# A change to a kernel

A Trainium2 kernel in Tile for eight cores. Each change is traced through the code before it is run; then its result is given, and at the end why.

## The reference

~~~python
import numpy as np
import jax
import jax.numpy as jnp
def _softmax(x, axis=-1):
    return jax.nn.softmax(x, axis=axis)
def _gelu(x):
    return jax.nn.gelu(x, approximate=True)
def _silu(x):
    return jax.nn.silu(x)
def _sigmoid(x):
    return jax.nn.sigmoid(x)
def _layernorm(x, axis=-1, eps=1e-5):
    m = jnp.mean(x, axis=axis, keepdims=True)
    v = jnp.var(x, axis=axis, keepdims=True)
    return (x - m) / jnp.sqrt(v + eps)
def _scatter_add(tgt, idx, src, axis=0):
    return tgt.at[idx].add(src)
def _segment_sum(src, seg, n):
    return jax.ops.segment_sum(src, seg, n)
kernel_name = 'mk_rec_standalone_d1_rec_18f4fe'
def setup_float32(seed: int = 0):
    np.random.seed(seed)
    _w = jnp.asarray
    def _rec_inputs():
        import jax
        import jax.numpy as jnp
        _rk = jax.random.key(0)
        r_inputs = 7.22013e-05 + 1.00017 * jax.random.normal(jax.random.fold_in(_rk, 1), (4096, 32, 64), jnp.float32)
        return r_inputs
    r_inputs = _rec_inputs()
    def _L0_rec_setup():
        import jax, jax.numpy as jnp
        import numpy as np
        key = jax.random.key(0)
        k1, k2 = jax.random.split(key)
        B, F, D = (4096, 32, 64)
        P = F * (F - 1) // 2
        inputs = jax.random.normal(k1, (B, F, D), dtype=jnp.float32)
        W = jax.random.normal(k2, (P, D, D), dtype=jnp.float32) * 0.05
        return {'inputs': inputs, 'W': W}
    _L0_rec_all = _L0_rec_setup()
    _L0_rec_in = {k: v for k, v in _L0_rec_all.items() if k in ('W', )}
    del _L0_rec_all
    return {
        "r_inputs": r_inputs,
        "L0_rec_W": _L0_rec_in["W"],
    }
def reference_float32(r_inputs, L0_rec_W):
    import jax
    import jax.numpy as jnp
    def _L0_rec_ref(inputs, W):
        import jax, jax.numpy as jnp
        import numpy as np
        F = inputs.shape[1]
        idx_i, idx_j = np.triu_indices(F, k=1)
        vi = inputs[:, idx_i, :]
        vj = inputs[:, idx_j, :]
        vidots = jnp.einsum('bpd,pde->bpe', vi, W)
        return vidots * vj
    y = _L0_rec_ref(r_inputs, L0_rec_W)
    return y
def setup_inputs():
    return {k: jnp.asarray(v).astype(jnp.bfloat16) for k, v in setup_float32(0).items()}
def reference(**inputs):
    out = reference_float32(**{k: v.astype(jnp.float32) for k, v in inputs.items()})
    return jax.tree.map(lambda v: v.astype(jnp.bfloat16), out)
~~~

## The kernel

This version passes the check below.

~~~python
from concourse import mybir, masks
import concourse.bass as bass
from concourse.libnrt import PhysicalAddress
from concourse.replica_groups import get_dma_mask_from_physical, logical_to_physical_core_id
Pool = mybir.EngineType.Pool
ORDERED = {mybir.EngineType.PE, mybir.EngineType.DVE, mybir.EngineType.Activation, mybir.EngineType.SP}
MULT = mybir.AluOpType.mult
F, D, NP = 32, 64, 496
GROUP = 1024
NG = 4
CMAX = 32 * D
P0 = 20
I0 = 24
NT = F - I0
def input_shard_spec():
    return {}
def pair_off(i):
    return sum(F - 1 - q for q in range(i))
def w_off(i):
    return sum(F - 1 - q for q in range(i % 2, i, 2))
def segments(c0, c1):
    out = []
    for i in range(F - 1):
        a, b = pair_off(i) * D, pair_off(i + 1) * D
        lo, hi = max(a, c0), min(b, c1)
        if lo < hi:
            out.append((i, lo, hi))
    return out
def chunk_list(g):
    sizes = [P0] + [32] * 14 if g == 0 else [32] * 15 + [16]
    assert sum(sizes) * D == (pair_off(I0) * D if g == 0 else NP * D)
    res, p = [], 0
    for s in sizes:
        res.append((p * D, (p + s) * D))
        p += s
    return res
def kernel(tc, ins, outs):
    nc = tc.nc
    dt = mybir.dt.bfloat16
    f32 = mybir.dt.float32
    x = ins["r_inputs"][:, :, :].rearrange("b f d -> b (f d)")
    w = ins["L0_rec_W"]
    out = outs[0][:, :, :].rearrange("b q e -> b (q e)")
    with (
        tc.sbuf_pool(name="const", bufs=1) as cpool,
        tc.sbuf_pool(name="xp", bufs=2) as xpool,
        tc.sbuf_pool(name="xt", bufs=1) as xtpool,
        tc.sbuf_pool(name="st", bufs=2) as spool,
        tc.sbuf_pool(name="rb", bufs=3) as rpool,
        tc.psum_pool(name="ps", bufs=3) as ppool,
        tc.psum_pool(name="pt", bufs=2) as tpool,
    ):
        ident = cpool.tile([128, 128], dt, name="ident")
        masks.make_identity(nc, ident[:])
        wsb = cpool.tile([128, 256 * D], dt, name="wsb")
        xs0 = xpool.tile([128, 3, F * D], dt, name="xs")
        xbuf = {0: xs0}
        xflat = xs0[:].rearrange("p s c -> p (s c)")
        xlocal = [xflat[:, (4 + b) * NT * D:(5 + b) * NT * D] for b in range(8)]
        def load_w(i, q0=0, q1=None, eng=nc.sync):
            n = (F - 1 - i if q1 is None else q1) - q0
            po = pair_off(i) + q0
            wo = w_off(i) + q0
            dst = wsb[(i % 2) * 64:(i % 2) * 64 + 64, wo * D:(wo + n) * D]
            eng.dma_start(
                out=dst.rearrange("d (p e) -> d p e", e=D),
                in_=w[po:po + n, :, :].rearrange("p d e -> d p e"),
            )
        nc.sync.dma_start(out=xlocal[0], in_=x[0:128, I0 * D:F * D])
        load_w(I0)
        pid = nc.partition_id()
        def load_x(g, s, f0=0, f1=F, eng=nc.sync):
            row = g * GROUP + (pid // 2 if s == 0 else pid % 4 + 3 if s == 1 else 7) * 128
            eng.dma_start(out=xbuf[g][:, s, f0 * D:f1 * D], in_=x[bass.ds(row, 128), f0 * D:f1 * D])
        def transpose_x(xs, xT, s, m0, m1, copy=nc.scalar.copy):
            pt = tpool.tile([128, 8 * 128], dt, name="pt")
            for m in range(m0, m1):
                q = m - m0
                nc.tensor.transpose(pt[:, q * 128:(q + 1) * 128], xs[:, s, m * 128:(m + 1) * 128], ident[:])
            copy(xT[:, s, m0 * 128:m1 * 128], pt[:, 0:(m1 - m0) * 128])
        def compute(xs, xT, s, st, c0, c1):
            for i, slo, shi in segments(c0, c1):
                h = (i % 2) * 64
                base = pair_off(i) * D
                for lo in range(slo, shi, 1024):
                    hi = min(lo + 1024, shi)
                    ps = ppool.tile([128, 1024], f32, name="ps")
                    for b in range(lo, hi, 512):
                        e = min(b + 512, hi)
                        wc = w_off(i) * D + b - base
                        nc.tensor.matmul(
                            ps[:, b - lo:e - lo],
                            xT[h:h + 64, s, (i // 2) * 128:(i // 2 + 1) * 128],
                            wsb[h:h + 64, wc:wc + e - b],
                            start=True, stop=True,
                        )
                    xc = (i + 1) * D + lo - base
                    nc.vector.tensor_tensor(
                        st[:, s, lo - c0:hi - c0], ps[:, 0:hi - lo], xs[:, s, xc:xc + hi - lo], MULT
                    )
        def on(s):
            return tc.If(pid > 0 if s == 0 else (pid + 7) % 8 < 3 if s == 1 else pid == 1)
        def local_transpose(xT, b):
            pt = tpool.tile([128, 8 * 128], dt, name="pt")
            for q in range(NT // 2):
                nc.tensor.transpose(pt[:, q * 128:(q + 1) * 128], xlocal[b][:, q * 128:(q + 1) * 128], ident[:])
            dst = xT[:].rearrange("p s c -> p (s c)")[:, b * 512:b * 512 + NT * D]
            if b == 0:
                nc.vector.tensor_copy(dst, pt[:, 0:NT * D])
            else:
                nc.scalar.copy(dst, pt[:, 0:NT * D])
        def local_compute(xT, b, dst, i0, i1, ahead=None):
            for i in range(i0, i1):
                if ahead is not None and i == I0 + 2:
                    local_transpose(xT, ahead)
                h = (i % 2) * 64
                n = (F - 1 - i) * D
                wc = w_off(i) * D
                lc = (pair_off(i) - pair_off(I0)) * D
                t = b * 512 + (i - I0) // 2 * 128
                ps = ppool.tile([128, 1024], f32, name="ps")
                nc.tensor.matmul(
                    ps[:, 0:n], xT[h:h + 64, t // 2048, t % 2048:t % 2048 + 128], wsb[h:h + 64, wc:wc + n],
                    start=True, stop=True,
                )
                xc = (i + 1 - I0) * D
                nc.vector.tensor_tensor(dst[:, lc:lc + n], ps[:, 0:n], xlocal[b][:, xc:xc + n], MULT)
        def local_store(b, dst, i0=I0, i1=F - 1):
            c0, c1 = pair_off(i0) * D, pair_off(i1) * D
            lc = pair_off(I0) * D
            nc.sync.dma_start(out=out[b * 128:b * 128 + 128, c0:c1], in_=dst[:, c0 - lc:c1 - lc])
        def receive_tiles():
            near = rpool.tile([128, 3, CMAX], dt, name="near")
            mid = rpool.tile([128, 3, CMAX], dt, name="mid")
            far = rpool.tile([128, 2, CMAX], dt, name="far")
            return near, mid, far
        def local_load(b0, b1):
            nc.sync.dma_start(
                out=xflat[:, (4 + b0) * NT * D:(4 + b1) * NT * D].rearrange("p (b c) -> p b c", c=NT * D),
                in_=x[b0 * 128:b1 * 128, I0 * D:F * D].rearrange("(b p) c -> p b c", p=128),
            )
        def local_part(xT):
            near, mid, far = receive_tiles()
            dst = [near[:, 0, :], near[:, 1, :], near[:, 2, :], mid[:, 0, :], mid[:, 1, :], mid[:, 2, :],
                   far[:, 0, :], far[:, 1, :]]
            with tc.If(pid == 0):
                load_w(I0 + 1)
                local_load(1, 2)
                load_w(I0 + 2)
                load_w(I0 + 3)
                local_load(2, 4)
                local_transpose(xT, 0)
                local_compute(xT, 0, dst[0], I0, I0 + 1)
                local_store(0, dst[0], I0, I0 + 1)
                load_w(I0 + 4)
                load_w(I0 + 5)
                local_compute(xT, 0, dst[0], I0 + 1, I0 + 3)
                local_store(0, dst[0], I0 + 1, I0 + 3)
                load_w(I0 + 6)
                local_load(4, 8)
                local_transpose(xT, 1)
                local_compute(xT, 1, dst[1], I0, I0 + 2)
                local_store(1, dst[1], I0, I0 + 2)
                local_compute(xT, 0, dst[0], I0 + 3, F - 1)
                local_store(0, dst[0], I0 + 3, F - 1)
                local_compute(xT, 1, dst[1], I0 + 2, F - 1, 2)
                local_store(1, dst[1], I0 + 2, F - 1)
                for b in range(2, 8):
                    local_compute(xT, b, dst[b], I0, F - 1, b + 1 if b < 7 else None)
            return dst
        with tc.manual_schedule(engines=ORDERED):
            w_done = 1
            rounds = 0
            for g in range(NG):
                chunks = chunk_list(g)
                xT = xtpool.tile([128, 3, 16 * 128], dt, name="xT")
                xs = xbuf[g]
                if g == 0:
                    fa = P0 + 1
                    with on(0):
                        load_x(0, 0, 0, fa, nc.scalar)
                        load_w(0, 0, P0, nc.scalar)
                    for s in (1, 2):
                        with on(s):
                            load_x(0, s, 0, fa, nc.scalar)
                    warm = cpool.tile([128, 1], dt, name="warm")
                    nc.scalar.copy(warm[:], ident[:, 0:1])
                    dst = local_part(xT)
                    plan = {
                        0: ["n0", 2, "f0", "f1", "m0", 3, "n1", "n2", 4, "m1", "m2"],
                        1: [5, "n0", "f0", "f1", 6, "m0", "n1", "n2", 7, "m1", "m2"],
                    }
                m_done = 0
                for ci, (c0, c1) in enumerate(chunks):
                    n = c1 - c0
                    first = g == 0 and ci == 0
                    st = spool.tile([128, 3, CMAX], dt, name="st")
                    last_i = segments(c0, c1)[-1][0]
                    m_want = {0: 1 if first else 8, 1: 8}.get(ci, 16)
                    m_want = max(m_want, min(16, last_i // 2 + 1))
                    w_want = F - 1 if ci == len(chunks) - 1 else min(F - 1, last_i + 3)
                    def slot(s):
                        m = m_done
                        while m < m_want:
                            e = min(m + 8, m_want)
                            transpose_x(xs, xT, s, m, e, *([nc.vector.tensor_copy] if first and s == 0 else []))
                            m = e
                        if g == 0 and s == 0 and not first:
                            for i in range(w_done, w_want):
                                if i != I0:
                                    load_w(i)
                        compute(xs, xT, s, st, c0, c1)
                        if ci == 8 and g + 1 < NG:
                            if s == 0:
                                xbuf[g + 1] = xpool.tile([128, 3, F * D], dt, name="xs")
                            load_x(g + 1, s)
                    for s in range(3):
                        with on(s):
                            slot(s)
                            if first:
                                if s == 0:
                                    load_w(0, P0)
                                load_x(0, s, fa, eng=nc.scalar if s else nc.sync)
                    if first:
                        with on(0):
                            load_w(1, eng=nc.scalar)
                    if first:
                        w_want = 2
                    m_done = m_want
                    w_done = max(w_done, w_want)
                    near, mid, far = receive_tiles()
                    rounds += 1
                    with tc.collective(
                        replica_groups=[list(range(8))], shared_outs=[near[:], mid[:], far[:]], sems=4,
                        alternate_barrier_sems=True, stream=rounds % 2,
                    ) as cc:
                        near_sem, more_sem, mid_sem, far_sem = cc.sems
                        for arm in tc.SwitchCoreId([Pool], n=128):
                            rank = arm.logical % 8
                            base = arm.logical - rank
                            pas = [PhysicalAddress.from_phys(logical_to_physical_core_id(base + r)) for r in range(8)]
                            mask = [get_dma_mask_from_physical(p.phys, pas[0].phys) for p in pas]
                            cnt = [bin(m).count("1") for m in mask]
                            def send(dst, src, sem):
                                cc.remote_dma(dst, src, remote_sem=sem, pid=pas[0].pnc, routing_id=pas[0].rid,
                                              dma_engine_mask=mask[rank])
                            if rank == 0:
                                cc.wait_entry_barrier(synchronizes=[])
                                cc.wait_inc(near_sem, cnt[1], acquire=[near[:, 0, :]])
                                cc.wait_inc(more_sem, 2 * cnt[1], acquire=[near[:, 1:3, :]])
                                cc.wait_inc(mid_sem, 2 * (cnt[2] + cnt[3]), acquire=[mid[:]])
                                cc.wait_inc(far_sem, sum(cnt[4:]), acquire=[far[:]])
                            elif rank == 1:
                                for s in range(3):
                                    send(near[:, s, 0:n], st[:, s, 0:n], near_sem if s == 0 else more_sem)
                            elif rank < 4:
                                a = (rank - 2) * 64
                                send(mid[a:a + 64, 0, 0:n], st[a:a + 64, 0, 0:n], mid_sem)
                                send(mid[:, rank - 1, 0:n], st[:, 1, 0:n], mid_sem)
                            else:
                                a = (rank % 2) * 64
                                send(far[a:a + 64, rank // 2 - 2, 0:n], st[a:a + 64, 0, 0:n], far_sem)
                    with tc.If(pid == 0):
                        slots = {"n0": (near, 0, 0), "f0": (far, 0, 2), "f1": (far, 1, 3), "m0": (mid, 0, 1),
                                 "n1": (near, 1, 4), "n2": (near, 2, 7), "m1": (mid, 1, 5), "m2": (mid, 2, 6)}
                        for what in plan.get(rounds - 1, slots):
                            if what in slots:
                                buf, k, bt = slots[what]
                                r0 = g * GROUP + bt * 128
                                nc.sync.dma_start(out=out[r0:r0 + 128, c0:c1], in_=buf[:, k, 0:n])
                            else:
                                local_store(what, dst[what])
~~~

## The check

Each version is built for the chip and then run in the instruction-level simulator with its race detector on. The run must end, and the outputs must be finite and agree with the reference within bounds. A version can fail by a data race, a semaphore race, a deadlock, NaN or inf, wrong values, a read of memory that it has not written, or a refusal by the build. The simulator fills memory that was never written with NaN and refuses most reads of bytes that still belong to an earlier tile. Tile gives a tile its slot at its first write; tiles of one tag take their slots in the order in which the code first writes them, while other ready work may be reordered; a deadlock over slots is found when the kernel is built.

## Change 1, to the kernel above

~~~diff
--- before.py
+++ after.py
@@ -9,9 +9,10 @@
 GROUP = 1024
 NG = 4
 CMAX = 32 * D
-P0 = 20
+FIRST = (8, 12)
 I0 = 24
 NT = F - I0
+LOCAL = (0, 4, 7, 5, 6)
 def input_shard_spec():
     return {}
 def pair_off(i):
@@ -27,8 +28,8 @@
             out.append((i, lo, hi))
     return out
 def chunk_list(g):
-    sizes = [P0] + [32] * 14 if g == 0 else [32] * 15 + [16]
-    assert sum(sizes) * D == (pair_off(I0) * D if g == 0 else NP * D)
+    sizes = [*FIRST] + [32] * 14 + [NP - pair_off(I0)] if g == 0 else [32] * 15 + [16]
+    assert sum(sizes) == NP
     res, p = [], 0
     for s in sizes:
         res.append((p * D, (p + s) * D))
@@ -56,7 +57,8 @@
         xs0 = xpool.tile([128, 3, F * D], dt, name="xs")
         xbuf = {0: xs0}
         xflat = xs0[:].rearrange("p s c -> p (s c)")
-        xlocal = [xflat[:, (4 + b) * NT * D:(5 + b) * NT * D] for b in range(8)]
+        place = {0: 11, 4: 10, 7: 9, 6: 8, 5: 7}
+        xlocal = {b: xflat[:, k * NT * D:(k + 1) * NT * D] for b, k in place.items()}
         def load_w(i, q0=0, q1=None, eng=nc.sync):
             n = (F - 1 - i if q1 is None else q1) - q0
             po = pair_off(i) + q0
@@ -67,7 +69,8 @@
                 in_=w[po:po + n, :, :].rearrange("p d e -> d p e"),
             )
         nc.sync.dma_start(out=xlocal[0], in_=x[0:128, I0 * D:F * D])
-        load_w(I0)
+        for i in range(I0, I0 + 4):
+            load_w(i)
         pid = nc.partition_id()
         def load_x(g, s, f0=0, f1=F, eng=nc.sync):
             row = g * GROUP + (pid // 2 if s == 0 else pid % 4 + 3 if s == 1 else 7) * 128
@@ -104,27 +107,26 @@
             pt = tpool.tile([128, 8 * 128], dt, name="pt")
             for q in range(NT // 2):
                 nc.tensor.transpose(pt[:, q * 128:(q + 1) * 128], xlocal[b][:, q * 128:(q + 1) * 128], ident[:])
-            dst = xT[:].rearrange("p s c -> p (s c)")[:, b * 512:b * 512 + NT * D]
-            if b == 0:
-                nc.vector.tensor_copy(dst, pt[:, 0:NT * D])
-            else:
-                nc.scalar.copy(dst, pt[:, 0:NT * D])
-        def local_compute(xT, b, dst, i0, i1, ahead=None):
+            k = LOCAL.index(b)
+            dst = xT[:].rearrange("p s c -> p (s c)")[:, k * 512:k * 512 + NT * D]
+            (nc.vector.tensor_copy if b == 0 else nc.scalar.copy)(dst, pt[:, 0:NT * D])
+        def local_compute(xT, b, dst, i0, i1):
+            ps = ppool.tile([128, 1024], f32, name="ps")
+            at = [0, 512]
             for i in range(i0, i1):
-                if ahead is not None and i == I0 + 2:
-                    local_transpose(xT, ahead)
                 h = (i % 2) * 64
                 n = (F - 1 - i) * D
                 wc = w_off(i) * D
                 lc = (pair_off(i) - pair_off(I0)) * D
-                t = b * 512 + (i - I0) // 2 * 128
-                ps = ppool.tile([128, 1024], f32, name="ps")
+                t = LOCAL.index(b) * 512 + (i - I0) // 2 * 128
+                p = at[i % 2]
+                at[i % 2] += n
                 nc.tensor.matmul(
-                    ps[:, 0:n], xT[h:h + 64, t // 2048, t % 2048:t % 2048 + 128], wsb[h:h + 64, wc:wc + n],
+                    ps[:, p:p + n], xT[h:h + 64, t // 2048, t % 2048:t % 2048 + 128], wsb[h:h + 64, wc:wc + n],
                     start=True, stop=True,
                 )
                 xc = (i + 1 - I0) * D
-                nc.vector.tensor_tensor(dst[:, lc:lc + n], ps[:, 0:n], xlocal[b][:, xc:xc + n], MULT)
+                nc.vector.tensor_tensor(dst[:, lc:lc + n], ps[:, p:p + n], xlocal[b][:, xc:xc + n], MULT)
         def local_store(b, dst, i0=I0, i1=F - 1):
             c0, c1 = pair_off(i0) * D, pair_off(i1) * D
             lc = pair_off(I0) * D
@@ -134,100 +136,101 @@
             mid = rpool.tile([128, 3, CMAX], dt, name="mid")
             far = rpool.tile([128, 2, CMAX], dt, name="far")
             return near, mid, far
-        def local_load(b0, b1):
+        def local_load(b, n=1):
+            k = place[b]
             nc.sync.dma_start(
-                out=xflat[:, (4 + b0) * NT * D:(4 + b1) * NT * D].rearrange("p (b c) -> p b c", c=NT * D),
-                in_=x[b0 * 128:b1 * 128, I0 * D:F * D].rearrange("(b p) c -> p b c", p=128),
+                out=xflat[:, k * NT * D:(k + n) * NT * D].rearrange("p (b c) -> p b c", c=NT * D),
+                in_=x[b * 128:(b + n) * 128, I0 * D:F * D].rearrange("(b p) c -> p b c", p=128),
             )
-        def local_part(xT):
-            near, mid, far = receive_tiles()
-            dst = [near[:, 0, :], near[:, 1, :], near[:, 2, :], mid[:, 0, :], mid[:, 1, :], mid[:, 2, :],
-                   far[:, 0, :], far[:, 1, :]]
+        def local_part(xT, dst):
+            b0, b1, b2, b3, b4 = LOCAL
+            cuts = (I0, I0 + 2, I0 + 4, F - 1)
             with tc.If(pid == 0):
-                load_w(I0 + 1)
-                local_load(1, 2)
-                load_w(I0 + 2)
-                load_w(I0 + 3)
-                local_load(2, 4)
-                local_transpose(xT, 0)
-                local_compute(xT, 0, dst[0], I0, I0 + 1)
-                local_store(0, dst[0], I0, I0 + 1)
+                local_load(b1)
                 load_w(I0 + 4)
+                local_transpose(xT, b0)
+                local_compute(xT, b0, dst[b0], *cuts[0:2])
+                local_store(b0, dst[b0], *cuts[0:2])
                 load_w(I0 + 5)
-                local_compute(xT, 0, dst[0], I0 + 1, I0 + 3)
-                local_store(0, dst[0], I0 + 1, I0 + 3)
                 load_w(I0 + 6)
-                local_load(4, 8)
-                local_transpose(xT, 1)
-                local_compute(xT, 1, dst[1], I0, I0 + 2)
-                local_store(1, dst[1], I0, I0 + 2)
-                local_compute(xT, 0, dst[0], I0 + 3, F - 1)
-                local_store(0, dst[0], I0 + 3, F - 1)
-                local_compute(xT, 1, dst[1], I0 + 2, F - 1, 2)
-                local_store(1, dst[1], I0 + 2, F - 1)
-                for b in range(2, 8):
-                    local_compute(xT, b, dst[b], I0, F - 1, b + 1 if b < 7 else None)
-            return dst
+                local_compute(xT, b0, dst[b0], *cuts[1:3])
+                local_store(b0, dst[b0], *cuts[1:3])
+                local_load(b2)
+                local_load(b3, 2)
+                local_compute(xT, b0, dst[b0], *cuts[2:4])
+                local_store(b0, dst[b0], *cuts[2:4])
+                local_transpose(xT, b1)
+                for b, ahead in ((b1, b2), (b2, b3), (b3, b4), (b4, None)):
+                    local_compute(xT, b, dst[b], *cuts[0:2])
+                    if ahead is not None:
+                        local_transpose(xT, ahead)
+                    local_compute(xT, b, dst[b], *cuts[1:3])
+                    local_compute(xT, b, dst[b], *cuts[2:4])
         with tc.manual_schedule(engines=ORDERED):
             w_done = 1
             rounds = 0
+            dst = {}
+            plan = {
+                0: ["f0", "f1", "m0", "n0", "m1", "m2", "n1", "n2", 4],
+                1: ["f0", "f1", "m0", "n0", 7, "m1", "m2", "n1", "n2", 5, 6],
+            }
+            act = nc.scalar
             for g in range(NG):
                 chunks = chunk_list(g)
                 xT = xtpool.tile([128, 3, 16 * 128], dt, name="xT")
                 xs = xbuf[g]
                 if g == 0:
-                    fa = P0 + 1
+                    fa = FIRST[0] + 1
+                    p0, p1 = FIRST[0], sum(FIRST)
                     with on(0):
-                        load_x(0, 0, 0, fa, nc.scalar)
-                        load_w(0, 0, P0, nc.scalar)
+                        load_x(0, 0, 0, fa, act)
+                        load_w(0, 0, p0, act)
                     for s in (1, 2):
                         with on(s):
-                            load_x(0, s, 0, fa, nc.scalar)
+                            load_x(0, s, 0, fa, act)
+                    with on(0):
+                        load_w(0, p0, p1, act)
+                        load_x(0, 0, fa, F, act)
+                    for s in (1, 2):
+                        with on(s):
+                            load_x(0, s, fa, F, act)
                     warm = cpool.tile([128, 1], dt, name="warm")
-                    nc.scalar.copy(warm[:], ident[:, 0:1])
-                    dst = local_part(xT)
-                    plan = {
-                        0: ["n0", 2, "f0", "f1", "m0", 3, "n1", "n2", 4, "m1", "m2"],
-                        1: [5, "n0", "f0", "f1", 6, "m0", "n1", "n2", 7, "m1", "m2"],
-                    }
+                    act.copy(warm[:], ident[:, 0:1])
+                    sts = [spool.tile([128, 3, CMAX], dt, name="st") for _ in FIRST]
+                    dst = {b: sts[k // 3][:, k % 3, :] for k, b in enumerate(LOCAL)}
+                    local_part(xT, dst)
                 m_done = 0
                 for ci, (c0, c1) in enumerate(chunks):
                     n = c1 - c0
-                    first = g == 0 and ci == 0
-                    st = spool.tile([128, 3, CMAX], dt, name="st")
+                    start = g == 0 and ci < len(FIRST)
+                    part = g == 0 and ci == len(chunks) - 1
+                    st = sts[ci] if start else spool.tile([128, 3, CMAX], dt, name="st")
                     last_i = segments(c0, c1)[-1][0]
-                    m_want = {0: 1 if first else 8, 1: 8}.get(ci, 16)
-                    m_want = max(m_want, min(16, last_i // 2 + 1))
-                    w_want = F - 1 if ci == len(chunks) - 1 else min(F - 1, last_i + 3)
+                    m_want = 1 if g == 0 and ci == 0 else min(16, 4 * (ci + 1))
+                    assert part or m_want > last_i // 2
+                    w_want = I0 if ci >= len(chunks) - 2 else 2 if start else min(I0, last_i + 3)
                     def slot(s):
                         m = m_done
                         while m < m_want:
                             e = min(m + 8, m_want)
-                            transpose_x(xs, xT, s, m, e, *([nc.vector.tensor_copy] if first and s == 0 else []))
+                            transpose_x(xs, xT, s, m, e, nc.vector.tensor_copy if m == 0 and start else act.copy)
                             m = e
-                        if g == 0 and s == 0 and not first:
+                        if g == 0 and s == 0 and ci > 0:
+                            if ci == 1:
+                                load_w(0, p1, None, act)
                             for i in range(w_done, w_want):
-                                if i != I0:
-                                    load_w(i)
+                                load_w(i, eng=act)
                         compute(xs, xT, s, st, c0, c1)
                         if ci == 8 and g + 1 < NG:
                             if s == 0:
                                 xbuf[g + 1] = xpool.tile([128, 3, F * D], dt, name="xs")
-                            load_x(g + 1, s)
-                    for s in range(3):
-                        with on(s):
+                            load_x(g + 1, s, eng=act)
+                    for s in range(1 if part else 3):
+                        with (tc.If(pid > 1) if part else on(s)):
                             slot(s)
-                            if first:
-                                if s == 0:
-                                    load_w(0, P0)
-                                load_x(0, s, fa, eng=nc.scalar if s else nc.sync)
-                    if first:
-                        with on(0):
-                            load_w(1, eng=nc.scalar)
-                    if first:
-                        w_want = 2
-                    m_done = m_want
-                    w_done = max(w_done, w_want)
+                    m_done = max(m_done, m_want)
+                    if ci > 0:
+                        w_done = max(w_done, w_want)
                     near, mid, far = receive_tiles()
                     rounds += 1
                     with tc.collective(
@@ -246,24 +249,30 @@
                                               dma_engine_mask=mask[rank])
                             if rank == 0:
                                 cc.wait_entry_barrier(synchronizes=[])
-                                cc.wait_inc(near_sem, cnt[1], acquire=[near[:, 0, :]])
-                                cc.wait_inc(more_sem, 2 * cnt[1], acquire=[near[:, 1:3, :]])
-                                cc.wait_inc(mid_sem, 2 * (cnt[2] + cnt[3]), acquire=[mid[:]])
+                                if part:
+                                    cc.wait_inc(mid_sem, cnt[2] + cnt[3], acquire=[mid[:, 0, :]])
+                                else:
+                                    cc.wait_inc(near_sem, cnt[1], acquire=[near[:, 0, :]])
+                                    cc.wait_inc(more_sem, 2 * cnt[1], acquire=[near[:, 1:3, :]])
+                                    cc.wait_inc(mid_sem, 2 * (cnt[2] + cnt[3]), acquire=[mid[:]])
                                 cc.wait_inc(far_sem, sum(cnt[4:]), acquire=[far[:]])
                             elif rank == 1:
-                                for s in range(3):
+                                if part:
+                                    cc.wait_entry_barrier(synchronizes=[])
+                                for s in range(0 if part else 3):
                                     send(near[:, s, 0:n], st[:, s, 0:n], near_sem if s == 0 else more_sem)
                             elif rank < 4:
                                 a = (rank - 2) * 64
                                 send(mid[a:a + 64, 0, 0:n], st[a:a + 64, 0, 0:n], mid_sem)
-                                send(mid[:, rank - 1, 0:n], st[:, 1, 0:n], mid_sem)
+                                if not part:
+                                    send(mid[:, rank - 1, 0:n], st[:, 1, 0:n], mid_sem)
                             else:
                                 a = (rank % 2) * 64
                                 send(far[a:a + 64, rank // 2 - 2, 0:n], st[a:a + 64, 0, 0:n], far_sem)
                     with tc.If(pid == 0):
                         slots = {"n0": (near, 0, 0), "f0": (far, 0, 2), "f1": (far, 1, 3), "m0": (mid, 0, 1),
                                  "n1": (near, 1, 4), "n2": (near, 2, 7), "m1": (mid, 1, 5), "m2": (mid, 2, 6)}
-                        for what in plan.get(rounds - 1, slots):
+                        for what in ["f0", "f1", "m0"] if part else plan.get(rounds - 1, slots):
                             if what in slots:
                                 buf, k, bt = slots[what]
                                 r0 = g * GROUP + bt * 128
~~~

### Trace

1. Hunks in order.
 - Constants: `P0 = 20` becomes `FIRST = (8, 12)`; `LOCAL = (0, 4, 7, 5, 6)` is new.
 - `chunk_list`: group 0 gains a final chunk of `NP - pair_off(I0)` pairs.
 - `xlocal`: now a dict over slots 7 to 11 of `xflat`.
 - W preload: `load_w` for `range(I0, I0 + 4)` on sync, before `pid`, so on every core.
 - `local_transpose` and `local_compute`: xT index through `LOCAL.index(b)`; one `ps` tile per call, with offsets `at = [0, 512]`.
 - `local_load` and `local_part`: five blocks instead of eight; results go to `dst` views of two `st` tiles.
 - Main loop: `sts`, `part`, `m_want`, `w_want`, loads moved to the Activation queue.
 - Collective: the `part` round has only mid slot 0 and far traffic; rank 1 only waits on the entry barrier.
 - Stores: a `part` list and a new `plan`.

2. Chunk sums. `pair_off(24)` = 24·31 − 276 = 468. Group 0 has 8 + 12 + 14·32 = 468, plus 28 = 496, which satisfies `assert sum(sizes) == NP`. There are 17 chunks, ci 0 to 16. The others give 15·32 + 16 = 496.

3. `xlocal` places. `NT * D` = 512, and xs holds 3·2048 = 6144 = 12 slots. Slots 7 to 11 are columns 3584 to 6143, in bounds. `local_load(b3, 2)` has b3 = 5, k = 7, n = 2: it fills slots 7 and 8 with blocks 5 and 6, which matches `6: 8, 5: 7`. Does core 0 overwrite them with its own `load_x`? `on(0)` is pid > 0; `on(1)` gives (0+7)%8 = 7, not below 3; `on(2)` is pid == 1. Core 0 does no such load in any slot. On core 1 slot 11 is rewritten by `load_x(0, 2, ...)`, a WAW on one tile that Tile orders.

4. Local xT columns. k·512 for k = 4 is 2048, so t // 2048 = 1 and t % 2048 runs 0 to 384, inside xT. No 128-wide slice crosses s.

5. PSUM in `local_compute`. The `ps` tile is 4 KiB, two banks, with three buffers, and `pt` adds two banks: 8 in all.
 - Cut 24 to 26: i = 24 takes 0:448, i = 25 takes 512:896.
 - Cut 26 to 28: 0:320 and 512:768.
 - Cut 28 to 31: i = 28 takes 0:192, i = 29 takes 512:640, i = 30 takes 192:256.
 Could odd and even row tiles meet in a bank? Rows 0 to 63 always write the first bank and rows 64 to 127 the second. The second write to the first bank (i = 30) shares the row tile with i = 28. The Trainium skill's PSUM page says `first_mm` clears bits, not data, so i = 28's values survive a `start=True` from i = 30. VectorE reads against that bank are serialized by Tile's bank tracking within a tensor.

6. `st` slots. `sts` takes both buffers; `dst` places blocks 0, 4, 7 in `sts[0]` and 5, 6 in `sts[1]`. `sts[0]` is first written by block 0, `sts[1]` by block 5: the order of creation. Does chunk 2's `st` wait on something later than itself? The last reader of `sts[0]` is `local_store(7)`, and of `sts[1]` are `local_store(5)` and `local_store(6)`, all in `plan[1]`, issued in round 1 before chunk 2 is written. No cycle. On core 0 no `slot` call overwrites `dst`, since its guards are false.

7. Block coverage of group 0's last 28 pairs. Local blocks are 0, 4, 7, 5, 6. Block 0 is stored in three cuts inside `local_part`, 4 in round 0, 7, 5 and 6 in round 1. The `part` round runs `tc.If(pid > 1)`, where s = 0 rows are block pid // 2 = 1, 1, 2, 2, 3, 3. Stores are `["f0", "f1", "m0"]`, blocks 2, 3, 1. All eight are covered.

8. Part-round semaphores. Rank 0 waits for `cnt[2] + cnt[3]` on `mid_sem`; ranks 2 and 3 each send one mid transfer, since the second is under `if not part`. `far_sem` gets one send from each of ranks 4 to 7, matching `sum(cnt[4:])`. The near semaphores have no send and no wait. The counts agree.

9. Transposes. Group 0: m_want = 1, 8, 12, 16. At ci 1 the loop takes m = 1 to 8, at ci 2 8 to 12, at ci 3 12 to 16. Chunk 3 covers pairs 52 to 84, i = 1 and 2, needing m up to 1. At ci 16 m_done is 16. The assert holds.

10. W loads, first trips. ci 0 uses pairs 0 to 8, loaded by `load_w(0, 0, p0, act)`. ci 1 uses 8 to 20, loaded by `load_w(0, p0, p1, act)`. At ci 1, `load_w(0, p1, None, act)` brings 20 to 31 and `range(1, 2)` brings i = 1. ci 2 has last_i = 1, w_want = 4, and loads 2 and 3. Each i arrives before its compute. Middle trip: ci 14 covers pairs 404 to 436, last_i = 20 (430 to 441), w_want = 23. ci 15: `w_want = I0`, loading i = 23. Its pairs 436 to 468 end at i = 23.

11. W loads, last trip. At ci 16, w_done = 24 and `w_want` is again `I0` = 24, so `range(24, 24)` is empty. The segments of pairs 468 to 496 are i = 24 to 30. Who writes W for each on cores 2 to 7? i = 24 to 27 come from the unconditional preload. For i = 28, 29 and 30 the only calls are `load_w(I0 + 4)`, `load_w(I0 + 5)` and `load_w(I0 + 6)`, and all three stand inside `with tc.If(pid == 0):` in `local_part`. The earlier version reached them on other cores through `w_want = F - 1` in the last chunk, skipping only I0; the new `w_want` never exceeds I0. The loop is also guarded by `g == 0`, so no later group loads them.

12. Could another i's load cover those bytes? Even i: w_off(28) = 256 − 3 − 1 = 252 and w_off(30) = 255, with partitions 0 to 63. Odd i: w_off(29) = 240 − 2 = 238, with partitions 64 to 127. Each i owns its own range: i = 26 ends at 252 and i = 27 ends at 238. So wsb columns 252·64 to 256·64 (lower half) and 238·64 to 240·64 (upper half) are never written on cores 1 to 7. `wsb` has `bufs=1` in the const pool and no earlier tile is shown in its place.

13. Consequence. On cores 2 to 7 at ci 16, `compute` issues `nc.tensor.matmul` with `wsb[h:h + 64, wc:wc + e - b]` as moving operand for i = 28. That memory still holds the simulator's NaN fill, so ps becomes NaN, the multiply into `st` is NaN, and it travels through mid and far to `out`. Every schedule meets this. The same bytes are read again in the last chunks of groups 1 to 3, by core 1 too. The build sees a tile with writers, so nothing printed makes it refuse the kernel.

14. Remaining places. The Activation queue moves of `load_x` and `load_w` are plain HWDGE copies, legal there. Buffer sizes and pool counts are unchanged. Rank 1's entry-barrier wait with no sends could not be settled from the printed lines, but nothing in them shows a stall.

15. Weighing. The certain fault is the missing load of W rows i = 28 to 30 on cores other than 0. The bytes belong to no earlier tile and carry the NaN fill, so the likeliest report is NaN in the product or the output. An explicit refusal of the uninitialized read is the second possibility. The forecast is a failure by NaN.

Verdict before the run: it produces NaN or inf (chance of passing: 4 in 100).

### Result

The version read memory that it had not written, or went out of bounds.

~~~text
concourse.bass_interp.WorkerFailure: Worker process crashed during simulation: 3 (exit code 1), 4 (exit code 1), 5 (exit code 1), 7 (exit code 1), 8 (exit code 1)
Worker 3 raised RuntimeError: Attempt to read data for sbuf tensor wsb_120 (id: 7) accessed memory that's uninitialized
(The other workers' errors are in this exception's `raised`, and on stderr.)
~~~

## Trying a fix

Steps 11 to 13 found this fault. The message's `wsb_120` is the tile `wsb`; workers 3, 4, 5, 7 and 8 are likely cores 2 to 7 counted from one, with one of them missing from the list. The bytes are W for i = 28 to 30, kept from them by `w_want = I0`.

~~~diff
--- before.py
+++ after.py
@@ -209,5 +209,5 @@
                     m_want = 1 if g == 0 and ci == 0 else min(16, 4 * (ci + 1))
                     assert part or m_want > last_i // 2
-                    w_want = I0 if ci >= len(chunks) - 2 else 2 if start else min(I0, last_i + 3)
+                    w_want = F - 1 if ci >= len(chunks) - 2 else 2 if start else min(I0, last_i + 3)
                     def slot(s):
                         m = m_done
@@ -220,5 +220,6 @@
                                 load_w(0, p1, None, act)
                             for i in range(w_done, w_want):
-                                load_w(i, eng=act)
+                                if not I0 <= i < I0 + 4:
+                                    load_w(i, eng=act)
                         compute(xs, xT, s, st, c0, c1)
                         if ci == 8 and g + 1 < NG:
~~~

At ci 15 the range is 23 to 30, so cores 1 to 7 load 23, 28, 29 and 30 and skip the preloaded 24 to 27. Core 1 gets them too, although it skips the part slot, and needs them in later groups. At ci 16 the range is empty. No space is added, and Tile orders these writes against those in core 0's arm. The remaining risk is a fault in the part round, such as core 1's wait without sends, which the first stop hid. Chance of passing: 83 in 100.

The patched version passed the check.

The run confirms that W for i = 28 to 30 now reaches cores 1 to 7 before its first use, and that the part round, core 1's wait without sends included, passes the simulator; the patched version was not run on a chip. The patch cures the fault: it supplies the missing data. It gives up only the cap at `I0`; the preload, the part round and the queue moves stay.

## Why change 1 failed

The rule is the check's: most reads of never-written memory stop the run, as the read of `wsb` did here. Before the change, `w_want = F - 1` in group 0's last chunk, with only `I0` skipped, wrote these bytes under `on(0)` on every core but core 0, which had its own loads.

The output would be wrong on a chip too (not run): on cores 1 to 7 no DMA fills those bytes, so the matmuls would use leftover SBUF contents for pairs 490 to 496.

The trace in hindsight. The verdict, "it produces NaN or inf", was wrong in form: the cause was found, the form of failure was not. Steps 11 and 12 decided the cause, and they hold. Step 13 is false in "so ps becomes NaN": the read of `wsb` itself was refused, so no NaN travelled to `out` either. Step 15 is false in "the likeliest report is NaN in the product or the output"; it ranked the actual report, an "explicit refusal of the uninitialized read", second. Step 14 left rank 1's entry-barrier wait open; the patched version keeps those lines and passes, which settles that doubt in the simulator.

To carry over. When a change caps a shared load loop, or moves loads into or out of one core's branch, list for every core which indices its compute still reads and which load writes each one.
